# A change to a kernel

A Trainium2 kernel in Tile. Each change is traced through the code before it is run; then its result is given, and at the end why.

## The reference

~~~python
import numpy as np
import jax
import jax.numpy as jnp
def _softmax(x, axis=-1):
    return jax.nn.softmax(x, axis=axis)
def _gelu(x):
    return jax.nn.gelu(x, approximate=True)
def _silu(x):
    return jax.nn.silu(x)
def _sigmoid(x):
    return jax.nn.sigmoid(x)
def _layernorm(x, axis=-1, eps=1e-05):
    m = jnp.mean(x, axis=axis, keepdims=True)
    v = jnp.var(x, axis=axis, keepdims=True)
    return (x - m) / jnp.sqrt(v + eps)
def _scatter_add(tgt, idx, src, axis=0):
    return tgt.at[idx].add(src)
def _segment_sum(src, seg, n):
    return jax.ops.segment_sum(src, seg, n)
kernel_name = 'mk_prb_d1_jaxref_r2_013e1a'
def setup_inputs(seed: int=0):
    np.random.seed(seed)
    _w = jnp.asarray
    def _L0_attn_setup():
        import jax, jax.numpy as jnp
        import numpy as np
        H = 2048
        D = H // 4
        key = jax.random.key(seed)
        k1, k2, k3, k4, k5 = jax.random.split(key, 5)
        x = jax.random.normal(k1, (4, 2048, H), dtype=jnp.float32)
        s_in = 1.0 / np.sqrt(H)
        Wqkv = jax.random.normal(k2, (H, 3 * D), dtype=jnp.float32) * s_in
        bqkv = jax.random.normal(k3, (3 * D,), dtype=jnp.float32) * 0.01
        Wo = jax.random.normal(k4, (D, H), dtype=jnp.float32) * (1.0 / np.sqrt(D))
        bo = jax.random.normal(k5, (H,), dtype=jnp.float32) * 0.01
        return {'x': x, 'Wqkv': Wqkv, 'bqkv': bqkv, 'Wo': Wo, 'bo': bo}
    _L0_attn_in = _L0_attn_setup()
    def _L0_ffn_setup():
        import jax, jax.numpy as jnp
        import numpy as np
        IN_F = 2048
        OUT_F = 2048
        RANK = 8
        NUM_EXPERTS = 64
        TOP_K = 16
        ROUTER_DIM = 16
        ALPHA = 32
        SCALING = ALPHA / TOP_K
        BOTTLENECK = NUM_EXPERTS * RANK
        key = jax.random.key(seed)
        ks = jax.random.split(key, 5)
        x = jax.random.normal(ks[0], (4, 2048, IN_F), dtype=jnp.float32)
        bound_a = float(np.sqrt(6.0 / IN_F))
        A_w = jax.random.uniform(ks[1], (BOTTLENECK, IN_F), jnp.float32, -bound_a, bound_a)
        B_w = jax.random.normal(ks[2], (OUT_F, BOTTLENECK), dtype=jnp.float32) * 0.02
        Wq_w = jax.random.normal(ks[3], (ROUTER_DIM, IN_F), dtype=jnp.float32) * 0.02
        keys = jax.random.normal(ks[4], (NUM_EXPERTS, ROUTER_DIM), dtype=jnp.float32) * 0.01
        return {'x': x, 'A_w': A_w, 'B_w': B_w, 'Wq_w': Wq_w, 'keys': keys}
    _L0_ffn_in = _L0_ffn_setup()
    _d = {'L0_attn_x': _L0_attn_in['x'], 'L0_attn_Wqkv': _L0_attn_in['Wqkv'], 'L0_attn_bqkv': _L0_attn_in['bqkv'], 'L0_attn_Wo': _L0_attn_in['Wo'], 'L0_attn_bo': _L0_attn_in['bo'], 'L0_ffn_A_w': _L0_ffn_in['A_w'], 'L0_ffn_B_w': _L0_ffn_in['B_w'], 'L0_ffn_Wq_w': _L0_ffn_in['Wq_w'], 'L0_ffn_keys': _L0_ffn_in['keys']}
    _x0 = _d['L0_attn_x']
    _d['L0_attn_x'] = jax.random.normal(jax.random.fold_in(jax.random.key(seed), 1), (2, 2048, 2048), dtype=_x0.dtype)
    del _x0
    return _d
def reference(L0_attn_x, L0_attn_Wqkv, L0_attn_bqkv, L0_attn_Wo, L0_attn_bo, L0_ffn_A_w, L0_ffn_B_w, L0_ffn_Wq_w, L0_ffn_keys):
    def _L0_attn_ref(x, Wqkv, bqkv, Wo, bo):
        import jax, jax.numpy as jnp
        import numpy as np
        H = 2048
        D = H // 4
        B, S, C = x.shape
        d = C // 4
        qkv = jnp.einsum('bsc,cf->bsf', x, Wqkv) + bqkv
        qkv = qkv.reshape(B, S, 3, d)
        q, k, v = (qkv[:, :, 0], qkv[:, :, 1], qkv[:, :, 2])
        scale = 1.0 / jnp.sqrt(jnp.float32(d)).astype(x.dtype)
        attn = jnp.einsum('bqd,bkd->bqk', q, k) * scale
        attn = jax.nn.softmax(attn, axis=-1)
        out = jnp.einsum('bqk,bkd->bqd', attn, v)
        return jnp.einsum('bqd,dc->bqc', out, Wo) + bo
    def _L0_ffn_ref(x, A_w, B_w, Wq_w, keys):
        import jax, jax.numpy as jnp
        import numpy as np
        IN_F = 2048
        OUT_F = 2048
        RANK = 8
        NUM_EXPERTS = 64
        TOP_K = 16
        ROUTER_DIM = 16
        ALPHA = 32
        SCALING = ALPHA / TOP_K
        BOTTLENECK = NUM_EXPERTS * RANK
        q = jnp.einsum('bsd,rd->bsr', x, Wq_w)
        scores = jnp.einsum('bsr,er->bse', q, keys)
        top_vals, top_idx = jax.lax.top_k(scores, TOP_K)
        top_w = jax.nn.softmax(top_vals, axis=-1)
        gate = jnp.sum(jax.nn.one_hot(top_idx, NUM_EXPERTS, dtype=top_w.dtype) * top_w[..., None], axis=-2)
        z = jnp.einsum('bsd,nd->bsn', x, A_w)
        z = z.reshape(*z.shape[:-1], NUM_EXPERTS, RANK)
        z_gated = (z * gate[..., None]).reshape(*z.shape[:-2], BOTTLENECK)
        out = jnp.einsum('bsn,on->bso', z_gated, B_w) * SCALING
        return out
    x = L0_attn_x
    xn = _layernorm(x, axis=-1)
    x = x + _L0_attn_ref(xn, L0_attn_Wqkv, L0_attn_bqkv, L0_attn_Wo, L0_attn_bo) + _L0_ffn_ref(xn, L0_ffn_A_w, L0_ffn_B_w, L0_ffn_Wq_w, L0_ffn_keys)
    return x
_drawn_inputs = setup_inputs
def setup_inputs(seed=0):
    import zlib
    import numpy as np
    out = dict(_drawn_inputs(seed))
    spreads = {}
    factors = {'L0_attn_bqkv': 5.802, 'L0_attn_bo': 5.737}
    for name, (base, spread) in spreads.items():
        noise = np.random.default_rng([zlib.crc32(name.encode()), seed]).standard_normal(out[name].shape)
        drawn = base * np.exp(spread * noise) if base else spread * noise
        out[name] = jnp.asarray(drawn.astype(out[name].dtype))
    for name, factor in factors.items():
        out[name] = (out[name] * factor).astype(out[name].dtype)
    return out
~~~

## The kernel

This version passes the check below. Lines that stand in the diff are not repeated here, as marked.

~~~python
from contextlib import ExitStack
import concourse.bass as bass
import concourse.tile as tile
from concourse import mybir
from concourse.masks import make_identity
from concourse._compat import with_exitstack
F32 = mybir.dt.float32
FR = mybir.dt.float32r
AF = mybir.ActivationFunctionType
ALU = mybir.AluOpType
AX = mybir.AxisListType
PSUM = bass.MemoryType.PSUM
DRAM = bass.MemoryType.DRAM
P = 128
C = 2048
NCH = C // P
D = 512
ND = D // P
NE = 64
RANK = 8
RD = 16
TOPK = 16
T = 512
NT = T // P
VH = (D + RD) // 2
EPS = 1e-5
SCALE = 1.0 / (512.0 ** 0.5)
LOW = -3.0e38
# ... lines 29 to 60 stand in the diff
    k_d = [scratch(f"k_d{i}_", ND) for i in range(NB)]
# ... lines 62 to 383 stand in the diff
    from concourse.bass_utils import run_bass_kernel_spmd
    x = np.ascontiguousarray(inputs["L0_attn_x"]).reshape(-1, C)
    ntok = x.shape[0]
    wqkv = np.asarray(inputs["L0_attn_Wqkv"])
    bqkv = np.asarray(inputs["L0_attn_bqkv"])
    a_t = np.asarray(inputs["L0_ffn_A_w"]).T
    b_t = np.asarray(inputs["L0_ffn_B_w"]).T
    wq_t = np.asarray(inputs["L0_ffn_Wq_w"]).T
    stat = np.concatenate([wqkv[:, : 2 * D], a_t], axis=1)
    stat = stat.reshape(NCH, P, 3 * ND, P).transpose(2, 1, 0, 3)
    vr = np.concatenate([wqkv[:, 2 * D :], wq_t], axis=1)
    vr = vr.reshape(NCH, P, 2, VH).transpose(2, 1, 0, 3)
    ob = np.concatenate([np.asarray(inputs["L0_attn_Wo"]), b_t], axis=0)
    ob = ob.reshape(2 * ND, P, C // T, T).transpose(2, 1, 0, 3)
    data = {
        "x": x,
        "xT": x.T,
        "wst": stat,
        "wvr": vr,
        "wob": ob,
        "bqk": bqkv[: 2 * D].reshape(2 * ND, P).T,
        "bv": bqkv[2 * D :].reshape(1, D),
        "bo": np.asarray(inputs["L0_attn_bo"]).reshape(1, C),
        "keysT": np.asarray(inputs["L0_ffn_keys"]).T,
    }
    data = {f"in_{k}": np.ascontiguousarray(v) for k, v in data.items()}
    nc = bacc.Bacc("TRN2", target_bir_lowering=False, num_devices=1)
    args = [nc.dram_tensor(k, v.shape, mybir.dt.from_np(v.dtype), kind="ExternalInput").ap() for k, v in data.items()]
    args.append(nc.dram_tensor("out_y", (ntok, C), F32, kind="ExternalOutput").ap())
    with tile.TileContext(nc) as tc:
        attn_ffn_kernel(tc, *args)
    r = run_bass_kernel_spmd(nc, [data], core_ids=[0])
    return np.asarray(r.results[0]["out_y"]).reshape(np.asarray(inputs["L0_attn_x"]).shape)
~~~

## The check

Each version is built for the chip and then run in the instruction-level simulator with its race detector on. The run must end, and the outputs must be finite and agree with the reference within bounds. A version can fail by a data race, a semaphore race, a deadlock, NaN or inf, wrong values, a read of memory that it has not written, or a refusal by the build. The simulator fills memory that was never written with NaN and refuses most reads of bytes that still belong to an earlier tile. Tile gives a tile its slot at its first write; tiles of one tag take their slots in the order in which the code first writes them, while other ready work may be reordered; a deadlock over slots is found when the kernel is built. The race detector takes semaphore waits and drains, with what follows from them, as order. Queue order serves between TensorE's matmuls and transposes, except in the row-tile case below; on another engine it does not order a compute instruction's write after an earlier compute instruction's read, whatever the distance. It also counts as data races, when nothing orders them, two engines on one PSUM bank and 32-partition quadrant, reads included; two matmuls from different row tiles of one tiling mode into one bank and quadrant; and two Pool instructions in which different Q7 cores both read or both write the same 16 partitions, the cores being counted from each operand's start partition. A wait on an engine's compute instruction covers its earlier compute instructions. Most reads of SBUF or PSUM bytes last written under another tensor's name are refused, padding included.

## Change 1, to the kernel above

~~~diff
--- before.py
+++ after.py
@@ -29,32 +29,47 @@
 LAG = 19
 def raw(ap):
     return ap.bitcast(F32)
+class Ring:
+    def __init__(self, pool, *tags):
+        self.pool, self.tags, self.n = pool, tags, 0
+    def __call__(self, shape, dtype, name):
+        t = self.tags[self.n % len(self.tags)]
+        self.n += 1
+        return self.pool.tile(shape, dtype, name=name, tag=t, bufs=1)
+PASSES = ((1, 0), (0, 1), (0, 0))
 @with_exitstack
 def attn_ffn_kernel(ctx: ExitStack, tc, x, xT, wst, wvr, wob, bqk, bv, bo, keysT, out):
     nc = tc.nc
     NTOK = x.shape[0]
     SEQ = 2048
     NB = NTOK // T
-    NBATCH = NTOK // SEQ
     BPB = SEQ // T
     NK = SEQ // P
+    KC = 2 * ND
+    NN = C // T
     dram = ctx.enter_context(tc.tile_pool(name="scratch", bufs=1, space=DRAM))
     const = ctx.enter_context(tc.tile_pool(name="const", bufs=1))
+    sb = ctx.enter_context(tc.tile_pool(name="sb", bufs=1))
     psum = ctx.enter_context(tc.tile_pool(name="psum", bufs=1, space=PSUM))
+    def big(*js):
+        return Ring(sb, *(f"B{j}" for j in js))
+    def half(*js):
+        return Ring(sb, *(f"H{j}" for j in js))
     def acc():
         return psum.tile([P, T], F32, name="acc", tag="acc", bufs=7)
     def misc(shape=None):
         return psum.tile(shape or [P, T], F32, name="misc", tag="misc", bufs=1)
     ident = const.tile([P, P], F32, name="ident")
     make_identity(nc, ident)
-    ones = const.tile([P, P], F32, name="ones")
-    nc.vector.memset(ones, 1.0)
-    bqk_sb = const.tile([P, 2 * ND], F32, name="bqk_sb")
-    nc.sync.dma_start(bqk_sb, bqk)
+    nhalf = const.tile([P, NT], F32, name="nhalf")
+    nc.gpsimd.memset(nhalf, -0.5)
     def split_hi(hi, src):
         nc.scalar.copy(hi, src)
     def split_lo(lo, src, hi):
         nc.vector.tensor_tensor(lo, src, raw(hi), ALU.subtract)
+    def product(ps, st, mv, first, last):
+        for n, (a_, b_) in enumerate(PASSES):
+            nc.tensor.matmul(ps, st(a_), mv(b_), start=first and n == 0, stop=last and n == 2)
     def scratch(name, n):
         return [dram.tile([P, 2, T], F32, name=f"{name}{j}") for j in range(n)]
     q_d = [scratch(f"q_d{i}_", ND) for i in range(NB)]
@@ -62,322 +77,502 @@
     v_d = [scratch(f"v_d{i}_", NT) for i in range(NB)]
     z_d = [scratch(f"z_d{i}_", ND) for i in range(NB)]
     o_d = [scratch(f"o_d{i}_", ND) for i in range(NB)]
-    with ExitStack() as a:
-        pool = lambda name: a.enter_context(tc.tile_pool(name=name, bufs=1, reuse_waits="tile"))
-        pa = pool("proj")
-        bv_bc = pa.tile([P, D], F32, name="bv_bc")
+    pending = []
+    def store(dst, src):
+        pending.append((dst, src))
+    def flush():
+        for dst, src in pending:
+            nc.sync.dma_start(dst, src)
+        pending.clear()
+    r_xh = big(*range(22))
+    r_xs = big(22, 23, 24)
+    r_mb = big(25, 26)
+    r_ev = big(27, 28, 29, 30, 31)
+    r_wh = big(32, 33, 34, 35, 36, 37, 38, 39)
+    r_xc = half(0, 1, 2, 3)
+    r_g = half(4, 5, 6, 7)
+    r_ws = half(8, 9, 10, 11)
+    r_zt = half(12)
+    r_gT = half(13)
+    r_vt = half(14, 15)
+    r_sc = half(16)
+    r_wk = half(17)
+    r_qT = half(18)
+    bv_bc = half(19)([P, D], F32, "bv_bc")
+    kblk = half(20)([P, NT, NE], F32, "kblk")
+    bqk_sb = const.tile([P, 2 * ND], F32, name="bqk_sb")
+    def constants():
+        nc.sync.dma_start(bqk_sb, bqk)
         nc.sync.dma_start(bv_bc, bv.to_broadcast([P, D]))
-        kblk = pa.tile([P, NT, NE], F32, name="kblk")
         nc.gpsimd.memset(kblk, 0.0)
         for t in range(NT):
             nc.sync.dma_start(kblk[32 * t : 32 * t + RD, t, :], keysT)
-        nhalf = pa.tile([P, NT], F32, name="nhalf")
-        nc.gpsimd.memset(nhalf, -0.5)
-        def stats(i):
-            mv = pa.tile([P, NT, 2], F32, name="mv", bufs=2)
+    def rstd(dst, var, n):
+        ve = const.tile([P, NT], F32, name="ve", bufs=2)
+        nc.vector.tensor_scalar(ve[:, :n], var, EPS, None, ALU.add)
+        nc.gpsimd.tensor_tensor(dst, ve[:, :n], nhalf[:, :n], ALU.pow)
+    def row_stats(mv, xs, parts, st):
+        for xt in xs:
+            for h in range(xt.shape[1] // 512):
+                nc.vector.bn_stats(st[:, parts, :], xt[:, h * 512 : (h + 1) * 512])
+                parts += 1
+        if parts == 4:
+            nc.vector.bn_aggr(mv, st)
+        return parts
+    def stats(i):
+        mv = const.tile([P, NT, 2], F32, name="mv", bufs=2)
+        for t in range(NT):
+            st = const.tile([P, 4, 6], F32, name="st6", bufs=2)
+            parts = 0
+            for c in range(2):
+                xs = r_xs([P, 1024], F32, "xs")
+                r0 = i * T + t * P
+                nc.sync.dma_start(xs, x[r0 : r0 + P, c * 1024 : (c + 1) * 1024])
+                parts = row_stats(mv[:, t, :], [xs], parts, st)
+        mr = const.tile([P, 2, NT], F32, name="mr", bufs=2)
+        nc.vector.tensor_copy(mr[:, 0, :], mv[:, :, 0])
+        rstd(mr[:, 1, :], mv[:, :, 1], NT)
+        pt = misc([2 * NT, P])
+        nc.tensor.transpose(pt, mr.rearrange("p a t -> p (a t)"), ident)
+        ts = const.tile([2 * NT, P], F32, name="ts", bufs=1)
+        nc.scalar.copy(ts, pt)
+        sd = dram.tile([2 * NT, P], F32, name=f"sd{i}")
+        nc.sync.dma_start(sd, ts)
+        mb = r_mb([P, 2, T], F32, "mb")
+        nc.sync.dma_start(
+            mb.rearrange("p a t -> p (a t)"),
+            sd.rearrange("a b -> (a b)").unsqueeze(0).to_broadcast([P, 2 * T]),
+        )
+        return mb
+    def norm(i, mb):
+        xn = []
+        for c in range(NCH):
+            xc = r_xc([P, T], F32, "xc")
+            nc.sync.dma_start(xc, xT[c * P : (c + 1) * P, i * T : (i + 1) * T])
+            nc.vector.tensor_tensor(xc, xc, mb[:, 0, :], ALU.subtract)
+            nc.vector.tensor_tensor(xc, xc, mb[:, 1, :], ALU.mult)
+            xh = r_xh([P, 2, T], FR, "xh")
+            split_hi(xh[:, 0, :], xc)
+            split_lo(xh[:, 1, :], xc, xh[:, 0, :])
+            xn.append(xh)
+        return xn
+    def weights(src, shape):
+        ws = r_ws([P, *shape], F32, "ws")
+        nc.sync.dma_start(ws, src)
+        wh = r_wh([P, 2, *shape], FR, "wh")
+        split_hi(wh[:, 0], ws)
+        split_lo(wh[:, 1], ws, wh[:, 0])
+        return wh
+    def values_out(i, t, h, vs, qr, ps):
+        w = VH if h == 0 else D - VH
+        sl = slice(h * VH, h * VH + w)
+        vt = r_vt([P, VH], F32, "vt")
+        nc.vector.tensor_tensor(vt[:, :w], ps[:, :w], bv_bc[:, sl], ALU.add)
+        split_hi(vs[:, 0, sl], vt[:, :w])
+        split_lo(vs[:, 1, sl], vt[:, :w], vs[:, 0, sl])
+        if h == 1:
+            nc.scalar.copy(qr[:, t, :RD], ps[:, w:VH])
+            store(v_d[i][t], raw(vs))
+    def router_in():
+        qr = const.tile([P, NT, 32], F32, name="qr", bufs=2)
+        nc.gpsimd.memset(qr, 0.0)
+        return qr
+    def values(i, xn):
+        vs = [r_ev([P, 2, D], FR, "vs") for t in range(NT)]
+        qr = router_in()
+        for h in range(2):
+            ps = [acc() for t in range(NT)]
+            for c2 in range(NCH // 2):
+                wh = weights(wvr[h, :, 2 * c2 : 2 * c2 + 2, :], [2, VH])
+                for cc in range(2):
+                    c = 2 * c2 + cc
+                    for t in range(NT):
+                        sl = slice(t * P, (t + 1) * P)
+                        product(
+                            ps[t][:, :VH], lambda a: xn[c][:, a, sl], lambda b: wh[:, b, cc, :],
+                            c == 0, c == NCH - 1,
+                        )
+            flush()
             for t in range(NT):
-                st = pa.tile([P, 4, 6], F32, name="st", bufs=2)
-                for c in range(2):
-                    xs = pa.tile([P, 1024], F32, name="xs", bufs=3)
-                    r0 = i * T + t * P
-                    nc.sync.dma_start(xs, x[r0 : r0 + P, c * 1024 : (c + 1) * 1024])
-                    for h in range(2):
-                        nc.vector.bn_stats(st[:, 2 * c + h, :], xs[:, h * 512 : (h + 1) * 512])
-                nc.vector.bn_aggr(mv[:, t, :], st)
-            mr = pa.tile([P, 2, NT], F32, name="mr", bufs=2)
-            nc.vector.tensor_copy(mr[:, 0, :], mv[:, :, 0])
-            ve = pa.tile([P, NT], F32, name="ve", bufs=2)
-            nc.vector.tensor_scalar(ve, mv[:, :, 1], EPS, None, ALU.add)
-            nc.gpsimd.tensor_tensor(mr[:, 1, :], ve, nhalf, ALU.pow)
-            pt = misc([2 * NT, P])
-            nc.tensor.transpose(pt, mr.rearrange("p a t -> p (a t)"), ident)
-            ts = pa.tile([2 * NT, P], F32, name="ts", bufs=2)
-            nc.scalar.copy(ts, pt)
-            sd = dram.tile([2 * NT, P], F32, name=f"sd{i}")
-            nc.sync.dma_start(sd, ts)
-            mb = pa.tile([P, 2, T], F32, name="mb", bufs=2)
-            nc.sync.dma_start(
-                mb.rearrange("p a t -> p (a t)"),
-                sd.rearrange("a b -> (a b)").unsqueeze(0).to_broadcast([P, 2 * T]),
+                values_out(i, t, h, vs[t], qr, ps[t])
+        return qr
+    def first_block():
+        xs0 = [r_xs, r_xs, r_xs] + [big(j) for j in range(16, 21)]
+        xn = [r_xh([P, 2, T], FR, "xh") for c in range(NCH)]
+        rows, mv = {}, const.tile([P, NT, 2], F32, name="mv", bufs=2)
+        rs = const.tile([P, NT], F32, name="rs")
+        def load(t, cols):
+            rows[t] = [xs0[2 * t + c]([P, 1024], F32, "xs") for c in range(2)]
+            for c in range(2):
+                for h in range(1024 // cols):
+                    a = h * cols
+                    nc.sync.dma_start(
+                        rows[t][c][:, a : a + cols],
+                        x[t * P : (t + 1) * P, c * 1024 + a : c * 1024 + a + cols],
+                    )
+        def normal(t):
+            st = const.tile([P, 4, 6], F32, name="st6", bufs=2)
+            row_stats(mv[:, t, :], rows[t], 0, st)
+            rstd(rs[:, t : t + 1], mv[:, t, 1:2], 1)
+            for c in range(2):
+                for h in range(2):
+                    v = rows[t][c][:, h * 512 : (h + 1) * 512]
+                    nc.vector.tensor_scalar(
+                        v, v, mv[:, t, 0:1], rs[:, t : t + 1], ALU.subtract, ALU.mult
+                    )
+        def turn(t):
+            sl = slice(t * P, (t + 1) * P)
+            for g in range(NCH // 4):
+                pt = acc()
+                for j in range(4):
+                    c = 4 * g + j
+                    k = (c % 8) * P
+                    nc.tensor.transpose(pt[:, j * P : (j + 1) * P], rows[t][c // 8][:, k : k + P], ident)
+                for j in range(4):
+                    c = 4 * g + j
+                    pj = pt[:, j * P : (j + 1) * P]
+                    split_hi(xn[c][:, 0, sl], pj)
+                    split_lo(xn[c][:, 1, sl], pj, xn[c][:, 0, sl])
+        def pieces(c2):
+            return [weights(wvr[h, :, 2 * c2 : 2 * c2 + 2, :], [2, VH]) for h in range(2)]
+        def mul(ps, wh, t, c2):
+            sl = slice(t * P, (t + 1) * P)
+            for cc in range(2):
+                c = 2 * c2 + cc
+                for h in range(2):
+                    product(
+                        ps[t % 2][h][:, :VH], lambda a: xn[c][:, a, sl], lambda b: wh[h][:, b, cc, :],
+                        c == 0, c == NCH - 1,
+                    )
+        N2 = NCH // 2
+        EARLY = 2
+        vs = [r_ev([P, 2, D], FR, "vs") for t in range(NT)]
+        qr = router_in()
+        load(0, 512)
+        normal(0)
+        wh = {}
+        wh[0] = pieces(0)
+        load(1, 1024)
+        turn(0)
+        wh[1] = pieces(1)
+        constants()
+        ps = [[acc() for h in range(2)] for t in range(2)]
+        for c2 in range(EARLY):
+            mul(ps, wh[c2], 0, c2)
+        normal(1)
+        turn(1)
+        for c2 in range(EARLY):
+            mul(ps, wh[c2], 1, c2)
+        load(2, 1024)
+        load(3, 1024)
+        for c2 in range(EARLY, N2):
+            w = pieces(c2)
+            mul(ps, w, 0, c2)
+            mul(ps, w, 1, c2)
+            if c2 in (3, 5):
+                normal(c2 // 2 + 1)
+            if c2 in (5, 7):
+                turn(c2 // 2)
+        for t in range(2):
+            for h in range(2):
+                values_out(0, t, h, vs[t], qr, ps[t][h])
+        ps = [[acc() for h in range(2)] for t in range(2)]
+        for c2 in range(N2):
+            w = pieces(c2)
+            mul(ps, w, 2, c2)
+            mul(ps, w, 3, c2)
+        flush()
+        for t in range(2, 4):
+            for h in range(2):
+                values_out(0, t, h, vs[t], qr, ps[t % 2][h])
+        return xn, qr
+    def router(i, qr):
+        pt = misc([P, P])
+        nc.tensor.transpose(pt, qr.rearrange("p t r -> p (t r)"), ident)
+        qT = r_qT([P, P], F32, "qT")
+        nc.scalar.copy(qT, pt)
+        psc = misc([P, NT, NE])
+        nc.tensor.matmul(
+            psc.rearrange("p t e -> p (t e)"), qT, kblk.rearrange("p t e -> p (t e)"),
+            start=True, stop=True,
+        )
+        sc = r_sc([P, NT, NE], F32, "sc")
+        nc.scalar.copy(sc, psc)
+        wk = r_wk([P, NT, NE], F32, "wk")
+        m8 = const.tile([P, NT, 2, 8], F32, name="m8")
+        for t in range(NT):
+            nc.vector.max(m8[:, t, 0, :], sc[:, t, :])
+            nc.vector.match_replace(wk[:, t, :], m8[:, t, 0, :], sc[:, t, :], LOW)
+            nc.vector.max(m8[:, t, 1, :], wk[:, t, :])
+            nc.vector.match_replace(wk[:, t, :], m8[:, t, 1, :], wk[:, t, :], LOW)
+        nc.vector.tensor_tensor(
+            sc, sc, m8[:, :, 0, 0:1].to_broadcast([P, NT, NE]), ALU.subtract
+        )
+        nc.scalar.activation(sc, sc, AF.Exp)
+        nc.vector.scalar_tensor_tensor(wk, wk, LOW, sc, ALU.is_equal, ALU.mult)
+        sm = const.tile([P, NT], F32, name="sm")
+        nc.vector.tensor_reduce(sm, wk, AX.X, ALU.add)
+        nc.vector.reciprocal(sm, sm)
+        nc.vector.tensor_scalar(sm, sm, 2.0, None, ALU.mult)
+        nc.vector.tensor_tensor(
+            wk, wk, sm.unsqueeze(2).to_broadcast([P, NT, NE]), ALU.mult
+        )
+        return wk
+    def gates(i, wk):
+        pg = misc([NE, T])
+        for t in range(NT):
+            nc.tensor.transpose(pg[:, t * P : (t + 1) * P], wk[:, t, :], ident)
+        gT = r_gT([NE, T], F32, "gT")
+        nc.scalar.copy(gT, pg)
+        gd = dram.tile([NE, RANK, T], F32, name=f"gd{i}")
+        nc.sync.dma_start(gd, gT.unsqueeze(1).to_broadcast([NE, RANK, T]))
+        gx = []
+        gf = gd.rearrange("e r t -> (e r) t")
+        for n in range(ND):
+            g = r_g([P, T], F32, "g")
+            nc.sync.dma_start(g, gf[n * P : (n + 1) * P, :])
+            gx.append(g)
+        return gx
+    def ftile(i, f, xn, gx):
+        ps = acc()
+        for c4 in range(NCH // 4):
+            wh = weights(wst[f, :, 4 * c4 : 4 * c4 + 4, :], [4, P])
+            for cc in range(4):
+                c = 4 * c4 + cc
+                product(
+                    ps, lambda a: wh[:, a, cc, :], lambda b: xn[c][:, b, :], c == 0, c == NCH - 1
+                )
+        flush()
+        ev = r_ev([P, 2, T], FR, "ev")
+        if f < 2 * ND:
+            b = bqk_sb[:, f : f + 1]
+            nc.scalar.activation(ev[:, 0, :], ps, AF.Identity, bias=b)
+            nc.vector.scalar_tensor_tensor(
+                ev[:, 1, :], ps, b, raw(ev[:, 0, :]), ALU.add, ALU.subtract
             )
-            return mb
-        def norm(i, mb):
-            xn = []
-            for c in range(NCH):
-                xc = pa.tile([P, T], F32, name="xc", bufs=4)
-                nc.sync.dma_start(xc, xT[c * P : (c + 1) * P, i * T : (i + 1) * T])
-                nc.vector.tensor_tensor(xc, xc, mb[:, 0, :], ALU.subtract)
-                nc.vector.tensor_tensor(xc, xc, mb[:, 1, :], ALU.mult)
-                xh = pa.tile([P, 2, T], FR, name="xh", bufs=22)
-                split_hi(xh[:, 0, :], xc)
-                split_lo(xh[:, 1, :], xc, xh[:, 0, :])
-                xn.append(xh)
-            return xn
-        def weights(src, shape):
-            n = shape[0] * shape[1]
-            ws = pa.tile([P, *shape], F32, name="ws", tag=f"ws", bufs=4)
-            nc.sync.dma_start(ws, src)
-            wh = pa.tile([P, 2, *shape], FR, name="wh", tag=f"wh", bufs=8)
-            split_hi(wh[:, 0], ws)
-            split_lo(wh[:, 1], ws, wh[:, 0])
-            return wh
-        def values(i, xn):
-            vs = [pa.tile([P, 2, D], FR, name="vs", tag="ev", bufs=5) for t in range(NT)]
-            qr = pa.tile([P, NT, 32], F32, name="qr", bufs=2)
-            nc.gpsimd.memset(qr, 0.0)
-            for h in range(2):
-                ps = [acc() for t in range(NT)]
-                for c2 in range(NCH // 2):
-                    wh = weights(wvr[h, :, 2 * c2 : 2 * c2 + 2, :], [2, VH])
-                    for cc in range(2):
-                        c = 2 * c2 + cc
-                        for t in range(NT):
-                            sl = slice(t * P, (t + 1) * P)
-                            for n, (a_, b_) in enumerate(((1, 0), (0, 1), (0, 0))):
-                                nc.tensor.matmul(
-                                    ps[t][:, :VH], xn[c][:, a_, sl], wh[:, b_, cc, :],
-                                    start=(c == 0 and n == 0), stop=(c == NCH - 1 and n == 2),
-                                )
-                w = VH if h == 0 else D - VH
-                for t in range(NT):
-                    sl = slice(h * VH, h * VH + w)
-                    vt = pa.tile([P, VH], F32, name="vt", bufs=2)
-                    nc.vector.tensor_tensor(vt[:, :w], ps[t][:, :w], bv_bc[:, sl], ALU.add)
-                    split_hi(vs[t][:, 0, sl], vt[:, :w])
-                    split_lo(vs[t][:, 1, sl], vt[:, :w], vs[t][:, 0, sl])
-                    if h == 1:
-                        nc.scalar.copy(qr[:, t, :RD], ps[t][:, w:VH])
-                        nc.sync.dma_start(v_d[i][t], raw(vs[t]))
-            return qr
-        def router(i, qr):
-            pt = misc([P, P])
-            nc.tensor.transpose(pt, qr.rearrange("p t r -> p (t r)"), ident)
-            qT = pa.tile([P, P], F32, name="qT", bufs=1)
-            nc.scalar.copy(qT, pt)
-            psc = misc([P, NT, NE])
-            nc.tensor.matmul(
-                psc.rearrange("p t e -> p (t e)"), qT, kblk.rearrange("p t e -> p (t e)"),
-                start=True, stop=True,
+            dst = (q_d if f < ND else k_d)[i][f % ND]
+        else:
+            zt = r_zt([P, T], F32, "zt")
+            nc.vector.tensor_tensor(zt, ps, gx[f - 2 * ND], ALU.mult)
+            split_hi(ev[:, 0, :], zt)
+            split_lo(ev[:, 1, :], zt, ev[:, 0, :])
+            dst = z_d[i][f - 2 * ND]
+        store(dst, raw(ev))
+    NSTEP = NB * NK
+    kt, qt, S, pt_, M, L, av = {}, {}, {}, {}, {}, {}, {}
+    def load_k(b, kb):
+        for dc in range(ND):
+            t = r_kt([P, 2, T], FR, "kt")
+            nc.sync.dma_start(raw(t), k_d[b * BPB + kb][dc])
+            kt[b, kb, dc] = t
+    def load_q(blk):
+        for dc in range(ND):
+            t = r_qt([P, 2, T], FR, "qt")
+            nc.sync.dma_start(raw(t), q_d[blk][dc])
+            qt[blk, dc] = t
+    xn, qr = first_block()
+    for i in range(NB):
+        if i:
+            qr = values(i, xn)
+        wk = router(i, qr)
+        last = i == NB - 1
+        if last:
+            n = r_xh.n
+            spare = [(n + j) % 22 for j in range(6)]
+            used = [(n + 6 + j) % 22 for j in range(16)]
+            r_kt = big(*spare[:4], *spare[4:], *used[:10])
+            r_qt = big(22, 23, 24, 25, 26, *used[10:13])
+            rest = used[13:]
+            load_q(0)
+            load_k(0, 0)
+        nxt = gx = None
+        for f in range(3 * ND):
+            if f == 1:
+                gx = gates(i, wk)
+            if f == 4 and not last:
+                mb = stats(i + 1)
+            if f == 3 * ND - 1 and not last:
+                nxt = norm(i + 1, mb)
+            ftile(i, f, xn, gx)
+        xn = nxt
+    r_st = half(0, 1, 2, 3, 19, 20, 14, 15, 16, 17)
+    r_sp = big(*rest, 30, 31)
+    r_M = half(8, 9)
+    r_mw = half(10)
+    r_mbc = half(11)
+    r_L = half(4, 5)
+    r_rl = half(6)
+    r_ot = half(7, 12)
+    r_oh = big(27, 28, 29)
+    r_ph = big(32, 33, 34, 35)
+    r_vt = big(36, 37, 38, 39)
+    ones = const.tile([P, P], F32, name="ones")
+    nc.vector.memset(ones, 1.0)
+    onesr = const.tile([P, P], FR, name="onesr")
+    nc.scalar.copy(onesr, ones)
+    def score(s):
+        blk, k = divmod(s, NK)
+        b = blk // BPB
+        ps = acc()
+        sl = slice((k % NT) * P, (k % NT + 1) * P)
+        for dc in range(ND):
+            product(
+                ps, lambda a: kt[b, k // NT, dc][:, a, sl], lambda c: qt[blk, dc][:, c, :],
+                dc == 0, dc == ND - 1,
             )
-            sc = pa.tile([P, NT, NE], F32, name="sc", bufs=1)
-            nc.scalar.copy(sc, psc)
-            wk = pa.tile([P, NT, NE], F32, name="wk", bufs=1)
-            m8 = pa.tile([P, NT, 2, 8], F32, name="m8", bufs=1)
+        e = s % 20
+        if e < 10:
+            st = r_st([P, T], F32, "st")
+        elif e % 2 == 0:
+            S[s + 1] = r_sp([P, 2, T], F32, "sp")
+            st = S[s + 1][:, 0, :]
+        else:
+            st = S[s][:, 1, :]
+        nc.scalar.copy(st, ps)
+        S[s] = st
+        if k == 1:
+            M[blk] = r_M([P, T], F32, "M")
+            nc.vector.tensor_tensor(M[blk], S[s - 1], st, ALU.max)
+        elif k > 1:
+            nc.vector.tensor_tensor(M[blk], M[blk], st, ALU.max)
+    def maxes(blk):
+        pm = misc([P, NT, P])
+        for j in range(NT):
+            nc.tensor.transpose(pm[:, j, :], M[blk][:, j * P : (j + 1) * P], ident)
+        mx = const.tile([P, NT], F32, name="mx", bufs=2)
+        nc.vector.tensor_reduce(mx, pm, AX.X, ALU.max)
+        mw = r_mw([P, NT, P], F32, "mw")
+        nc.vector.tensor_copy(mw, mx.unsqueeze(2).to_broadcast([P, NT, P]))
+        M[blk] = mw
+    def spread(blk):
+        pm = misc()
+        for j in range(NT):
+            nc.tensor.transpose(pm[:, j * P : (j + 1) * P], M[blk][:, j, :], ident)
+        M[blk] = r_mbc([P, T], F32, "mbc")
+        nc.scalar.copy(M[blk], pm)
+    def soft(s):
+        blk, k = divmod(s, NK)
+        st = S[s]
+        nc.vector.tensor_tensor(st, st, M[blk], ALU.subtract)
+        nc.scalar.activation(st, st, AF.Exp, scale=SCALE)
+        ph = r_ph([P, 2, T], FR, "ph")
+        split_hi(ph[:, 0, :], st)
+        split_lo(ph[:, 1, :], st, ph[:, 0, :])
+        pt_[s] = ph
+        if k == 1:
+            L[blk] = r_L([P, T], F32, "L")
+            nc.vector.tensor_tensor(L[blk], S[s - 1], st, ALU.add)
+        elif k > 1:
+            nc.vector.tensor_tensor(L[blk], L[blk], st, ALU.add)
+    def weigh(s):
+        blk, k = divmod(s, NK)
+        b = blk // BPB
+        if k == 0:
+            av[blk] = [acc() for d in range(ND)]
+        vt = r_vt([P, 2, D], FR, "vt")
+        nc.sync.dma_start(raw(vt), v_d[b * BPB + k // NT][k % NT])
+        if k == NK - 1:
+            pl = misc()
+            nc.tensor.matmul(pl, ones, L[blk], start=True, stop=True)
+            rl = r_rl([P, T], F32, "rl")
+            nc.vector.reciprocal(rl, pl)
+        ph = pt_[s]
+        for d in range(ND):
+            sl = slice(d * P, (d + 1) * P)
+            product(
+                av[blk][d], lambda a: vt[:, a, sl], lambda c: ph[:, c, :], k == 0, k == NK - 1
+            )
+        if k == NK - 1:
+            for d in range(ND):
+                ot = r_ot([P, T], F32, "ot")
+                nc.vector.tensor_tensor(ot, av[blk][d], rl, ALU.mult)
+                oh = r_oh([P, 2, T], FR, "oh")
+                split_hi(oh[:, 0, :], ot)
+                split_lo(oh[:, 1, :], ot, oh[:, 0, :])
+                nc.sync.dma_start(o_d[blk][d], raw(oh))
+    r_wo = half(8, 9, 10)
+    r_bo = half(16, 17, 18, 13)
+    r_xo = half(4, 0, 1, 2, 3)
+    r_wb, r_oz = None, None
+    wb, oz, bo_bc = {}, {}, []
+    def load_wb(n, c):
+        ws = r_wo([P, T], F32, "wo")
+        nc.sync.dma_start(ws, wob[n, :, c, :])
+        w = r_wb([P, 2, T], FR, "wb")
+        split_hi(w[:, 0, :], ws)
+        split_lo(w[:, 1, :], ws, w[:, 0, :])
+        wb[n, c] = w
+    def load_oz(i, c):
+        src = (o_d if c < ND else z_d)[i][c % ND]
+        j = r_oz[0] % 12
+        r_oz[0] += 1
+        if j < 8:
+            t = r_oz[1]([P, 2, T], FR, "oz")
+            nc.sync.dma_start(raw(t), src)
+            oz[i, c] = (t[:, 0, :], t[:, 1, :])
+        else:
+            t = [r_oz[2]([P, T], FR, "ozh") for a in range(2)]
+            for a in range(2):
+                nc.sync.dma_start(raw(t[a]), src[:, a, :])
+            oz[i, c] = t
+    def load_bo():
+        for n in range(NN):
+            t = r_bo([P, T], F32, "bo_bc")
+            nc.sync.dma_start(t, bo[:, n * T : (n + 1) * T].to_broadcast([P, T]))
+            bo_bc.append(t)
+    corder = list(range(ND, KC)) + list(range(ND))
+    for kb in range(1, BPB):
+        load_k(0, kb)
+    for s in range(NSTEP + LAG):
+        blk, k = divmod(s, NK)
+        if s < NSTEP:
+            score(s)
+            if k == 3 and blk + 1 < NB:
+                load_q(blk + 1)
+            if blk % BPB == BPB - 1 and k % NT == NT - 1 and blk + 1 < NB:
+                load_k(blk // BPB + 1, k // NT)
+        if 1 <= blk <= NB:
+            if k == 0:
+                maxes(blk - 1)
+            if k == 1:
+                spread(blk - 1)
+        if 0 <= s - LAG + 1 < NSTEP:
+            soft(s - LAG + 1)
+        if 0 <= s - LAG < NSTEP:
+            weigh(s - LAG)
+        e = s - NSTEP - 2
+        if e == 0:
+            kq = [int(t[1:]) for t in r_kt.tags + r_qt.tags]
+            r_wb = big(*kq[:8], *kq[16:], *(32 + j for j in range(8)), *rest, 30, 31, 27, 28, 29)
+            r_oz = [0, big(*kq[8:16]), half(14, 15, 19, 20, 5, 6, 7, 12)]
+        if 0 <= e < KC:
+            load_wb(0, corder[e])
+            load_oz(0, corder[e])
+            if e == 1:
+                load_bo()
+    for i in range(NB):
+        if i:
+            for c in corder:
+                load_oz(i, c)
+        for n in range(NN):
+            ns = slice(n * T, (n + 1) * T)
+            if i == 0 and n:
+                for c in corder:
+                    load_wb(n, c)
             for t in range(NT):
-                nc.vector.max(m8[:, t, 0, :], sc[:, t, :])
-                nc.vector.match_replace(wk[:, t, :], m8[:, t, 0, :], sc[:, t, :], LOW)
-                nc.vector.max(m8[:, t, 1, :], wk[:, t, :])
-                nc.vector.match_replace(wk[:, t, :], m8[:, t, 1, :], wk[:, t, :], LOW)
-            nc.vector.tensor_tensor(
-                sc, sc, m8[:, :, 0, 0:1].to_broadcast([P, NT, NE]), ALU.subtract
-            )
-            nc.scalar.activation(sc, sc, AF.Exp)
-            nc.vector.scalar_tensor_tensor(wk, wk, LOW, sc, ALU.is_equal, ALU.mult)
-            sm = pa.tile([P, NT], F32, name="sm", bufs=1)
-            nc.vector.tensor_reduce(sm, wk, AX.X, ALU.add)
-            nc.vector.reciprocal(sm, sm)
-            nc.vector.tensor_scalar(sm, sm, 2.0, None, ALU.mult)
-            nc.vector.tensor_tensor(
-                wk, wk, sm.unsqueeze(2).to_broadcast([P, NT, NE]), ALU.mult
-            )
-            pg = misc([NE, T])
-            for t in range(NT):
-                nc.tensor.transpose(pg[:, t * P : (t + 1) * P], wk[:, t, :], ident)
-            gT = pa.tile([NE, T], F32, name="gT", bufs=1)
-            nc.scalar.copy(gT, pg)
-            gd = dram.tile([NE, RANK, T], F32, name=f"gd{i}")
-            nc.sync.dma_start(gd, gT.unsqueeze(1).to_broadcast([NE, RANK, T]))
-            gx = []
-            gf = gd.rearrange("e r t -> (e r) t")
-            for n in range(ND):
-                g = pa.tile([P, T], F32, name="g", bufs=4)
-                nc.sync.dma_start(g, gf[n * P : (n + 1) * P, :])
-                gx.append(g)
-            return gx
-        def ftile(i, f, xn, gx):
-            ps = acc()
-            for c4 in range(NCH // 4):
-                wh = weights(wst[f, :, 4 * c4 : 4 * c4 + 4, :], [4, P])
-                for cc in range(4):
-                    c = 4 * c4 + cc
-                    for n, (a_, b_) in enumerate(((1, 0), (0, 1), (0, 0))):
-                        nc.tensor.matmul(
-                            ps, wh[:, a_, cc, :], xn[c][:, b_, :],
-                            start=(c == 0 and n == 0), stop=(c == NCH - 1 and n == 2),
-                        )
-            ev = pa.tile([P, 2, T], FR, name="ev", tag="ev", bufs=5)
-            if f < 2 * ND:
-                b = bqk_sb[:, f : f + 1]
-                nc.scalar.activation(ev[:, 0, :], ps, AF.Identity, bias=b)
-                nc.vector.scalar_tensor_tensor(
-                    ev[:, 1, :], ps, b, raw(ev[:, 0, :]), ALU.add, ALU.subtract
-                )
-                dst = (q_d if f < ND else k_d)[i][f % ND]
-            else:
-                zt = pa.tile([P, T], F32, name="zt", bufs=1)
-                nc.vector.tensor_tensor(zt, ps, gx[f - 2 * ND], ALU.mult)
-                split_hi(ev[:, 0, :], zt)
-                split_lo(ev[:, 1, :], zt, ev[:, 0, :])
-                dst = z_d[i][f - 2 * ND]
-            nc.sync.dma_start(dst, raw(ev))
-        mb = stats(0)
-        xn = norm(0, mb)
-        for i in range(NB):
-            qr = values(i, xn)
-            gx = router(i, qr)
-            nxt = None
-            for f in range(3 * ND):
-                if f == 4 and i + 1 < NB:
-                    mb = stats(i + 1)
-                if f == 3 * ND - 1 and i + 1 < NB:
-                    nxt = norm(i + 1, mb)
-                ftile(i, f, xn, gx)
-            xn = nxt
-    with ExitStack() as a:
-        pb = a.enter_context(tc.tile_pool(name="attn", bufs=1, reuse_waits="tile"))
-        NSTEP = NB * NK
-        kt, qt, S, pt_, rl, mbc, M, L, av = {}, {}, {}, {}, {}, {}, {}, {}, {}
-        def load_k(b, kb):
-            for dc in range(ND):
-                t = pb.tile([P, 2, T], FR, name="kt", bufs=16)
-                nc.sync.dma_start(raw(t), k_d[b * BPB + kb][dc])
-                kt[b, kb, dc] = t
-        def load_q(blk):
-            for dc in range(ND):
-                t = pb.tile([P, 2, T], FR, name="qt", bufs=8)
-                nc.sync.dma_start(raw(t), q_d[blk][dc])
-                qt[blk, dc] = t
-        def score(s):
-            blk, k = divmod(s, NK)
-            b = blk // BPB
-            if k == 0:
-                load_q(blk)
-            if blk % BPB == 0 and k % NT == 0:
-                load_k(b, k // NT)
-            ps = acc()
-            sl = slice((k % NT) * P, (k % NT + 1) * P)
-            for dc in range(ND):
-                for n, (a_, b_) in enumerate(((1, 0), (0, 1), (0, 0))):
-                    nc.tensor.matmul(
-                        ps, kt[b, k // NT, dc][:, a_, sl], qt[blk, dc][:, b_, :],
-                        start=(dc == 0 and n == 0), stop=(dc == ND - 1 and n == 2),
+                sl = slice(t * P, (t + 1) * P)
+                r0 = i * T + t * P
+                xs = r_xo([P, T], F32, "xo")
+                nc.sync.dma_start(xs, x[r0 : r0 + P, ns])
+                nc.vector.tensor_tensor(xs, xs, bo_bc[n], ALU.add)
+                ps = acc()
+                for c in corder:
+                    product(
+                        ps, lambda a: oz[i, c][a][:, sl], lambda b: wb[n, c][:, b, :],
+                        c == corder[0], c == corder[-1],
                     )
-            st = pb.tile([P, T], F32, name="st", bufs=20)
-            nc.scalar.copy(st, ps)
-            S[s] = st
-            if k == 1:
-                M[blk] = pb.tile([P, T], F32, name="M", bufs=2)
-                nc.vector.tensor_tensor(M[blk], S[s - 1], st, ALU.max)
-            elif k > 1:
-                nc.vector.tensor_tensor(M[blk], M[blk], st, ALU.max)
-        def maxes(blk):
-            pm = misc([P, NT, P])
-            for j in range(NT):
-                nc.tensor.transpose(pm[:, j, :], M[blk][:, j * P : (j + 1) * P], ident)
-            mx = pb.tile([P, NT], F32, name="mx", bufs=2)
-            nc.vector.tensor_reduce(mx, pm, AX.X, ALU.max)
-            mw = pb.tile([P, NT, P], F32, name="mw", bufs=1)
-            nc.vector.tensor_copy(mw, mx.unsqueeze(2).to_broadcast([P, NT, P]))
-            M[blk] = mw
-        def spread(blk):
-            pm = misc()
-            for j in range(NT):
-                nc.tensor.transpose(pm[:, j * P : (j + 1) * P], M[blk][:, j, :], ident)
-            mbc[blk] = pb.tile([P, T], F32, name="mbc", bufs=1)
-            nc.scalar.copy(mbc[blk], pm)
-        def soft(s):
-            blk, k = divmod(s, NK)
-            st = S[s]
-            nc.vector.tensor_tensor(st, st, mbc[blk], ALU.subtract)
-            nc.scalar.activation(st, st, AF.Exp, scale=SCALE)
-            ph = pb.tile([P, 2, T], FR, name="ph", bufs=4)
-            split_hi(ph[:, 0, :], st)
-            split_lo(ph[:, 1, :], st, ph[:, 0, :])
-            pt_[s] = ph
-            if k == 1:
-                L[blk] = pb.tile([P, T], F32, name="L", bufs=2)
-                nc.vector.tensor_tensor(L[blk], S[s - 1], st, ALU.add)
-            elif k > 1:
-                nc.vector.tensor_tensor(L[blk], L[blk], st, ALU.add)
-        def weigh(s):
-            blk, k = divmod(s, NK)
-            b = blk // BPB
-            if k == 0:
-                av[blk] = [acc() for d in range(ND)]
-            vt = pb.tile([P, 2, D], FR, name="vt", bufs=4)
-            nc.sync.dma_start(raw(vt), v_d[b * BPB + k // NT][k % NT])
-            if k == NK - 1:
-                pl = misc()
-                nc.tensor.matmul(pl, ones, L[blk], start=True, stop=True)
-                rl = pb.tile([P, T], F32, name="rl", bufs=1)
-                nc.vector.reciprocal(rl, pl)
-            ph = pt_[s]
-            for d in range(ND):
-                sl = slice(d * P, (d + 1) * P)
-                for n, (a_, b_) in enumerate(((1, 0), (0, 1), (0, 0))):
-                    nc.tensor.matmul(
-                        av[blk][d], vt[:, a_, sl], ph[:, b_, :],
-                        start=(k == 0 and n == 0), stop=(k == NK - 1 and n == 2),
-                    )
-            if k == NK - 1:
-                for d in range(ND):
-                    ot = pb.tile([P, T], F32, name="ot", bufs=2)
-                    nc.vector.tensor_tensor(ot, av[blk][d], rl, ALU.mult)
-                    oh = pb.tile([P, 2, T], FR, name="oh", bufs=3)
-                    split_hi(oh[:, 0, :], ot)
-                    split_lo(oh[:, 1, :], ot, oh[:, 0, :])
-                    nc.sync.dma_start(o_d[blk][d], raw(oh))
-        for s in range(NSTEP + LAG):
-            if s < NSTEP:
-                score(s)
-            blk, k = divmod(s, NK)
-            if 1 <= blk <= NB:
-                if k == 0:
-                    maxes(blk - 1)
-                if k == 1:
-                    spread(blk - 1)
-            if 0 <= s - LAG + 1 < NSTEP:
-                soft(s - LAG + 1)
-            if 0 <= s - LAG < NSTEP:
-                weigh(s - LAG)
-    with ExitStack() as a:
-        pc = a.enter_context(tc.tile_pool(name="outp", bufs=1, reuse_waits="tile"))
-        KC = 2 * ND
-        NN = C // T
-        wb = {}
-        bo_bc = pc.tile([P, C], F32, name="bo_bc")
-        nc.sync.dma_start(bo_bc, bo.to_broadcast([P, C]))
-        for i in range(NB):
-            oz = []
-            for c in range(KC):
-                t = pc.tile([P, 2, T], FR, name="oz", bufs=10)
-                nc.sync.dma_start(raw(t), (o_d if c < ND else z_d)[i][c % ND])
-                oz.append(t)
-            for n in range(NN):
-                ns = slice(n * T, (n + 1) * T)
-                if i == 0:
-                    for c in range(KC):
-                        ws = pc.tile([P, T], F32, name="wo", bufs=3)
-                        nc.sync.dma_start(ws, wob[n, :, c, :])
-                        w = pc.tile([P, 2, T], FR, name="wb", bufs=KC * NN)
-                        split_hi(w[:, 0, :], ws)
-                        split_lo(w[:, 1, :], ws, w[:, 0, :])
-                        wb[n, c] = w
-                for t in range(NT):
-                    sl = slice(t * P, (t + 1) * P)
-                    r0 = i * T + t * P
-                    xs = pc.tile([P, T], F32, name="xo", bufs=5)
-                    nc.sync.dma_start(xs, x[r0 : r0 + P, ns])
-                    nc.vector.tensor_tensor(xs, xs, bo_bc[:, ns], ALU.add)
-                    ps = acc()
-                    for c in range(KC):
-                        for m, (a_, b_) in enumerate(((1, 0), (0, 1), (0, 0))):
-                            nc.tensor.matmul(
-                                ps, oz[c][:, a_, sl], wb[n, c][:, b_, :],
-                                start=(c == 0 and m == 0), stop=(c == KC - 1 and m == 2),
-                            )
-                    nc.vector.tensor_tensor(xs, xs, ps, ALU.add)
-                    nc.sync.dma_start(out[r0 : r0 + P, ns], xs)
+                nc.vector.tensor_tensor(xs, xs, ps, ALU.add)
+                nc.sync.dma_start(out[r0 : r0 + P, ns], xs)
 def kernel(**inputs):
     import numpy as np
     import concourse.bacc as bacc
~~~

### Trace

1. Hunks in order.
   - The header adds `Ring`, which hands out tags B0..B39 and H0..H20 from one pool `sb`, each `bufs=1`. It also adds `PASSES` and `product`.
   - Constants move: `nhalf` is now in `const`, and `ones` is filled later.
   - `store`/`flush` put the DRAM writes of `vs` and `ev` into a list, `pending`.
   - `first_block` replaces stats/norm/values for block 0, with PE transposes into `acc`.
   - `router` is split into `router` and `gates`. `load_q(0)` and `load_k(0, 0)` move into the last projection block.
   - Scores use `r_st` and paired `r_sp` tiles. Softmax and weighing move to rings.
   - The output phase reuses tags for `wb`, `oz`, `bo_bc` and `xo`, and starts inside the attention tail. Its contraction order is now `corder`.

2. Space, bytes per partition.
   - B0..B31: 32 x 4096 = 131072. B32..B39 hold `wh` [2,2,264] fp32 = 4224 each, 33792.
   - H8..H11 hold `ws` [2,264] = 2112 each, 8448. The other 17 H tags are 2048 each, 34816. `sb` is 208128.
   - `const`, padded to 32: ident 512, nhalf 32, bqk_sb 32, mv 64, st6 192, ve 64, mr 64, ts 512, qr 1024, rs 32, m8 256, sm 32, mx 64, ones 512, onesr 512 = 3904.
   - The total is 212032 against about 208 KiB. It fits with about 800 bytes over.

3. PSUM: `acc` 7 + `misc` 1 = 8 banks. In `first_block`, `ps` holds four banks and `turn` takes the other three in rotation, each freed by its own copies. ACT reads `pj` for `split_hi` while DVE reads the same bank for `split_lo`. The Trainium skill's PSUM page counts read against read as a collision, but both go through one Tile tensor `pt`, whose same-bank accesses by two engines Tile serialises. Each DVE instruction has one PSUM input. No fault here.

4. `first_block` rows. t=0 takes B22, B23; t=1 takes B24, B16; t=2 takes B17, B18; t=3 takes B19, B20. `xn` is on B0..B15, so they are disjoint. `turn(0)` writes all of `xn[c][:, :, 0:128]` before `mul(..., 0, ...)` reads it. `turn(3)` runs at c2=7, before the second loop reads slice 3. `wh` pieces: c2=4 reuses the slots of c2=0, whose last reads are written earlier. Every `lambda` is called inside `product` at once, so late binding does no harm.

5. Can the last block's early loads overwrite a live `xh`? At i=7, `r_xh.n` = 128. The live tiles are indices 112..127, tags 2..17. `spare` = 18,19,20,21,0,1 and `used` = 2..17. `load_k(0, 0)` takes 18..21 and `load_q(0)` takes B22..B25. The last `mb` and `xs` were read during i=6. These are free, and `q_d[0]` and `k_d[0]` were flushed long before.

6. Score slots: 10 halves plus 5 pairs make 20 steps.
   - Step s reuses the slot of s-20, whose `soft` ran at step s-2.
   - For a pair, e.g. s=30 (e=10), the old tile holds steps 10 and 11. `soft(11)` ran at 29, and `soft(12)` at step 30 has k=12, so it does not read S[11].
   - The last step, 127, has e=7, so no half-written pair is left.
   - `mbc` is rewritten by `spread` in code before the previous block's last `soft`. That read does not depend on the stalled copy, so it can be scheduled and release the slot.

7. Output-phase tags. e=0 is s=130. The last M is read by `maxes` at s=128 and `mw` at s=129, so H8..H10 are free. kt's last read is score 127, so kq[:16] is free. At s=131 `bo_bc` takes H16, H17, last held by steps 108 and 109, whose `soft` ended at s=127. `load_oz` rotates 8 big tiles and 4 half pairs, 12 places for 8 live per block. No cycle shows.

8. The deferred stores. Does a slot get reused before its store is issued? `vs` takes ev indices 0..3. In block 0, vs[0] and vs[1] are flushed before the second pair. vs[2] and vs[3] go at the flush in `ftile` f=0, and index 7 (B29, the slot of vs[2]) comes at f=3. In later blocks f=11's `ev` is flushed inside `values`, h=0. Slot reuse holds.

9. Does every entry of `pending` get issued? `flush()` is called in three functions: `values`, `first_block` and `ftile`. In `ftile` the order is matmuls, then `flush()`, then `ev = r_ev(...)`, then `store(dst, raw(ev))`. So the entry from f is issued by f+1, and f=11's by the next block's `values`. For i=7, f=11 the call appends `(z_d[7][3], raw(ev))`. After it come `xn = nxt`, the new rings, and `score`, `soft`, `weigh`, `load_wb`, `load_oz` and the output loop. None of them calls `flush()`, and `weigh` stores `o_d` directly. The removed line `nc.sync.dma_start(dst, raw(ev))` used to issue this write at once.

10. Who reads those bytes? The output loop at i=7 runs `for c in corder: load_oz(i, c)`. With c=7, `src = (o_d if c < ND else z_d)[i][c % ND]` is `z_d[7][3]`. `scratch` gives each entry its own DRAM tile with its own name, and no other statement writes this one. The load therefore reads a tile that was never written.

11. Remaining places. All of `q_d` and `k_d`, and `z_d[7][0..2]`, are flushed by f=11 at the latest. `v_d[7]` is flushed at f=0. `gates` at f=1 precedes the first use of `gx` at f=8. `nhalf`, `kblk` and `bqk_sb` are written before their reads.

12. Weighing. Space is tight but adds up, and tag reuse and banks close. The one fault found is certain on every schedule: the final `z_d[7][3]` store never leaves the list, while its load is emitted. The forecast is a refused read of never-written memory. Had that read been let through, NaN would have reached the last 512 output rows.

Verdict before the run: it reads memory that it has not written, or goes out of bounds (chance of passing: 3 in 100).

### Result

The version produced NaN or inf.

~~~text
NonfiniteError: z_d7_3_200 has 65536 nan elements, 100%
~~~

## Trying a fix

Steps 9 and 10 found it. `z_d7_3_200` is `z_d[7][3]`; load 59 has `j = 59 % 12 = 11`, so each `src[:, a, :]` holds 128 x 512 = 65536 elements, all NaN. The last entry needs a `flush()` before attention rings reuse B29.

~~~diff
--- before.py
+++ after.py
@@ -396,4 +396,5 @@
             ftile(i, f, xn, gx)
         xn = nxt
+    flush()
     r_st = half(0, 1, 2, 3, 19, 20, 14, 15, 16, 17)
     r_sp = big(*rest, 30, 31)
~~~

After the projection loop `pending` holds only the `ev` of i=7, f=11, and the new `flush()` issues it. That `ev` is index 127 of `r_ev`, on B29, which only `r_oh` takes up later, so the store comes first. No tile or byte is added. The remaining risk is a race or wrong value in the output tail that the NaN hid; slot and space counts there agree, so a pass is likely. Chance of passing: 90 in 100.

The patched version passed the check.

The pass confirms the cause and shows no second fault in the check; the patched version was not run on a chip. The added `flush()` cures the fault: the missing write is issued. It keeps the deferral and gives up no part of the change. An `if last: flush()` after the loop over `f` would serve too. "which only `r_oh` takes up later" is false: `r_wb` also ends its tags with `27, 28, 29`.

## Why change 1 failed

The deciding rule is the check's stated NaN fill of memory that was never written: a DRAM tile that has a load and no issued store delivers that filling. Before the change the line `nc.sync.dma_start(dst, raw(ev))` at the end of `ftile` issued each write in the call that made it, so the last call needed no successor.

A chip would be harmed too (not run): 128 of the 1024 contraction rows for the last 512 tokens would come from whatever DRAM held.

The trace in hindsight. The forecast reached the right cause. Steps 9 and 10 decided it, by following the last `pending` entry to its reader. Step 12 missed the report in "a refused read of never-written memory": the read was reported as NaN elements. These numbers recount correctly: 212032 bytes against about 208 KiB, `r_xh.n` = 128 giving live tags 2 to 17, `ev` index 7 on B29, and score 127 with e=7. The patched version's pass settles in the check the doubts over space, tag reuse, shared `acc` banks and slot deadlock, since it keeps all those lines.

To carry over. When direct stores become a deferred list, follow the last entry appended on the final trip and find the flush that issues it before its reader. A flush placed ahead of the append leaves whatever is appended after it waiting for a later flush.
